# Reordering the tail of the attention/router pipeline, with spare payload buffers for the expert scatters

A Trainium2 kernel in raw Bass, reviewed for correctness before it was run.

## The reference

~~~python
import numpy as np
import jax
import jax.numpy as jnp
def _softmax(x, axis=-1):
    return jax.nn.softmax(x, axis=axis)
def _gelu(x):
    return jax.nn.gelu(x, approximate=True)
def _silu(x):
    return jax.nn.silu(x)
def _sigmoid(x):
    return jax.nn.sigmoid(x)
def _layernorm(x, axis=-1, eps=1e-05):
    m = jnp.mean(x, axis=axis, keepdims=True)
    v = jnp.var(x, axis=axis, keepdims=True)
    return (x - m) / jnp.sqrt(v + eps)
def _scatter_add(tgt, idx, src, axis=0):
    return tgt.at[idx].add(src)
def _segment_sum(src, seg, n):
    return jax.ops.segment_sum(src, seg, n)
kernel_name = 'mk_flamingo_gated_d1_seqx_r8_78bc29'
def setup_inputs(seed: int=0):
    np.random.seed(seed)
    _w = jnp.asarray
    def _rec_inputs():
        import jax
        import jax.numpy as jnp
        _rk = jax.random.key(seed)
        x = -0.000125 + 0.9999 * jax.random.normal(jax.random.fold_in(_rk, 1), (4, 512, 128), jnp.float32)
        _lenS = 512 - jax.random.randint(jax.random.fold_in(_rk, 7), (4,), 0, max(1, 512 // 4) + 1, jnp.int32)
        _lenS2 = 77 - jax.random.randint(jax.random.fold_in(_rk, 8), (4,), 0, max(1, 77 // 4) + 1, jnp.int32)
        _ctx_768P = jax.random.normal(jax.random.fold_in(_rk, 11), (4, 16, 96), jnp.float32)
        _ctx_768c = jax.random.dirichlet(jax.random.fold_in(_rk, 511), 0.3 * jnp.ones((16,), jnp.float32), (4, 77))
        _ctx_768t = jnp.einsum('bsk,bkd->bsd', _ctx_768c, _ctx_768P)
        _ctx_768t = _ctx_768t * jax.lax.rsqrt(jnp.mean(jnp.square(_ctx_768t)) + 1e-12) * 0.953939
        ctx_768 = 0.00272024 + 0.999456 * (_ctx_768t + 0.3 * jax.random.normal(jax.random.fold_in(_rk, 611), (4, 77, 96), jnp.float32))
        _g = jax.random.normal(jax.random.fold_in(_rk, 9001), (2, 1), jnp.float32)
        _g = jnp.sign(_g) * jnp.maximum(jnp.abs(_g), 1.0) + (_g == 0) * 1.0
        g_xattn = _g[0]
        g_ffn = _g[1]
        return (x, ctx_768, g_xattn, g_ffn)
    x, ctx_768, g_xattn, g_ffn = _rec_inputs()
    def _L0_xattn_setup():
        import jax, jax.numpy as jnp
        import numpy as np
        QUERY_DIM = 128
        CONTEXT_DIM = 96
        HEADS = 8
        DIM_HEAD = 64
        INNER = HEADS * DIM_HEAD
        key = jax.random.key(seed)
        ks = jax.random.split(key, 7)
        B, S, L = (8, 512, 77)
        x = jax.random.normal(ks[0], (B, S, QUERY_DIM), dtype=jnp.float32)
        context = jax.random.normal(ks[1], (B, L, CONTEXT_DIM), dtype=jnp.float32)
        Wq = jax.random.normal(ks[2], (QUERY_DIM, INNER), dtype=jnp.float32) * QUERY_DIM ** (-0.5)
        Wk = jax.random.normal(ks[3], (CONTEXT_DIM, INNER), dtype=jnp.float32) * CONTEXT_DIM ** (-0.5)
        Wv = jax.random.normal(ks[4], (CONTEXT_DIM, INNER), dtype=jnp.float32) * CONTEXT_DIM ** (-0.5)
        Wo = jax.random.normal(ks[5], (INNER, QUERY_DIM), dtype=jnp.float32) * INNER ** (-0.5)
        bo = jax.random.normal(ks[6], (QUERY_DIM,), dtype=jnp.float32) * 0.01
        return {'x': x, 'context': context, 'Wq': Wq, 'Wk': Wk, 'Wv': Wv, 'Wo': Wo, 'bo': bo}
    _L0_xattn_all = _L0_xattn_setup()
    _L0_xattn_in = {k: v for k, v in _L0_xattn_all.items() if k in ('Wq', 'Wk', 'Wv', 'Wo', 'bo')}
    del _L0_xattn_all
    def _L0_ffn_setup():
        import jax, jax.numpy as jnp
        import numpy as np
        B, S, D, E, F = (2, 256, 128, 8, 512)
        key = jax.random.key(seed)
        ks = jax.random.split(key, 4)
        return {'hidden_states': jax.random.normal(ks[0], (B, S, D), dtype=jnp.float32), 'Wr': jax.random.normal(ks[1], (D, E), dtype=jnp.float32) * (1.0 / np.sqrt(D)), 'W1': jax.random.normal(ks[2], (E, D, F), dtype=jnp.float32) * (1.0 / np.sqrt(D)), 'b1': jnp.zeros((E, F), dtype=jnp.float32), 'W2': jax.random.normal(ks[3], (E, F, D), dtype=jnp.float32) * (1.0 / np.sqrt(F)), 'b2': jnp.zeros((E, D), dtype=jnp.float32)}
    _L0_ffn_all = _L0_ffn_setup()
    _L0_ffn_in = {k: v for k, v in _L0_ffn_all.items() if k in ('Wr', 'W1', 'b1', 'W2', 'b2')}
    del _L0_ffn_all
    return {'x': x, 'ctx_768': ctx_768, 'g_xattn': g_xattn, 'g_ffn': g_ffn, 'L0_xattn_Wq': _L0_xattn_in['Wq'], 'L0_xattn_Wk': _L0_xattn_in['Wk'], 'L0_xattn_Wv': _L0_xattn_in['Wv'], 'L0_xattn_Wo': _L0_xattn_in['Wo'], 'L0_xattn_bo': _L0_xattn_in['bo'], 'L0_ffn_Wr': _L0_ffn_in['Wr'], 'L0_ffn_W1': _L0_ffn_in['W1'], 'L0_ffn_b1': _L0_ffn_in['b1'], 'L0_ffn_W2': _L0_ffn_in['W2'], 'L0_ffn_b2': _L0_ffn_in['b2']}
def reference(x, ctx_768, g_xattn, g_ffn, L0_xattn_Wq, L0_xattn_Wk, L0_xattn_Wv, L0_xattn_Wo, L0_xattn_bo, L0_ffn_Wr, L0_ffn_W1, L0_ffn_b1, L0_ffn_W2, L0_ffn_b2):
    import jax
    import jax.numpy as jnp
    def _L0_xattn_ref(x, context, Wq, Wk, Wv, Wo, bo):
        import jax, jax.numpy as jnp
        import numpy as np
        QUERY_DIM = 128
        CONTEXT_DIM = 96
        HEADS = 8
        DIM_HEAD = 64
        INNER = HEADS * DIM_HEAD
        B, S, _ = x.shape
        L = context.shape[1]
        scale = DIM_HEAD ** (-0.5)
        q = (x @ Wq).reshape(B, S, HEADS, DIM_HEAD).transpose(0, 2, 1, 3)
        k = (context @ Wk).reshape(B, L, HEADS, DIM_HEAD).transpose(0, 2, 1, 3)
        v = (context @ Wv).reshape(B, L, HEADS, DIM_HEAD).transpose(0, 2, 1, 3)
        attn = jnp.einsum('bhsd,bhld->bhsl', q, k) * scale
        attn = jax.nn.softmax(attn, axis=-1)
        out = jnp.einsum('bhsl,bhld->bhsd', attn, v)
        out = out.transpose(0, 2, 1, 3).reshape(B, S, INNER)
        return out @ Wo + bo
    def _L0_ffn_ref(hidden_states, Wr, W1, b1, W2, b2):
        import jax, jax.numpy as jnp
        import numpy as np
        B, S, D, E, F = (2, 256, 128, 8, 512)
        b, s, d = hidden_states.shape
        e = Wr.shape[1]
        x = hidden_states.reshape(b * s, d)
        router_logits = x @ Wr
        router_probs = jax.nn.softmax(router_logits, axis=-1)
        expert_idx = jnp.argmax(router_probs, axis=-1)
        p_max = jnp.max(router_probs, axis=-1, keepdims=True)
        def expert_mlp(w1, bb1, w2, bb2):
            h = jax.nn.gelu(x @ w1 + bb1, approximate=False)
            return h @ w2 + bb2
        outs = jax.vmap(expert_mlp)(W1, b1, W2, b2)
        onehot = jax.nn.one_hot(expert_idx, e, dtype=x.dtype)
        next_states = jnp.einsum('te,etd->td', onehot, outs)
        out = p_max * next_states
        return out.reshape(b, s, d)
    x = x + jnp.tanh(g_xattn[0]) * _L0_xattn_ref(_layernorm(x, axis=-1), ctx_768, L0_xattn_Wq, L0_xattn_Wk, L0_xattn_Wv, L0_xattn_Wo, L0_xattn_bo)
    x = x + jnp.tanh(g_ffn[0]) * _L0_ffn_ref(_layernorm(x, axis=-1), L0_ffn_Wr, L0_ffn_W1, L0_ffn_b1, L0_ffn_W2, L0_ffn_b2)
    return x
_drawn_inputs = setup_inputs
def setup_inputs(seed=0):
    import zlib
    import numpy as np
    out = dict(_drawn_inputs(seed))
    spreads = {'L0_ffn_b1': (0.0, 0.354), 'L0_ffn_b2': (0.0, 0.1)}
    factors = {'L0_xattn_bo': 3.489}
    for name, (base, spread) in spreads.items():
        noise = np.random.default_rng([zlib.crc32(name.encode()), seed]).standard_normal(out[name].shape)
        drawn = base * np.exp(spread * noise) if base else spread * noise
        out[name] = jnp.asarray(drawn.astype(out[name].dtype))
    for name, factor in factors.items():
        out[name] = (out[name] * factor).astype(out[name].dtype)
    return out
~~~

## The kernel before

This version passed the check below.

Parts that the change does not touch are left out, as marked.

~~~python
from contextlib import ExitStack
import concourse.bass as bass
from concourse import mybir
F32 = mybir.dt.float32
BF16 = mybir.dt.bfloat16
I32 = mybir.dt.int32
ALU = mybir.AluOpType
ACT = mybir.ActivationFunctionType
AX = mybir.AxisListType.X
P = 128
EPS = 1e-5
def flamingo_block(nc, x, ctx_t, g_xattn, g_ffn, Wq_t, Wk_t, Wv_t, Wo, bo, Wr, W1b1, W2, b2, out):
    B, S, D = x.shape
    C, _, L = ctx_t.shape
    INNER = Wq_t.shape[0]
    DH = 64
    H = INNER // DH
    E, F, _ = W2.shape
    assert W1b1.shape == (E, P, F + F // P)
    T = B * S // P
    NPAIR = T // 2
    PAIRS_PER_BATCH = S // P // 2
    HC = INNER // P
    HPC = P // DH
    FC = F // P
    HL = H * L
    HALF = HL // 2
    NCH = -(-HL // P)
    LASTC = HL - (NCH - 1) * P
    BL = B * L
    SCALE = float(DH) ** -0.5
    NTOK = B * S
    REGION = NTOK
    NJ = T + E - 1
    ROW = D + 4
    MEAN, RSTD, GATE, TOKEN = D, D + 1, D + 2, D + 3
    NW = 6
    DROP = float(2 * NTOK)
    assert D == P and HPC == 2 and HC * D == 512 and LASTC < P
    x_rows = x.rearrange("b s d -> (b s) d")
    out_rows = out.rearrange("b s d -> (b s) d")
    x_tiles = x_rows.rearrange("(t p) d -> p t d", p=P)
    scratch = nc.dram_tensor("expert_rows", [E * REGION, ROW], F32, kind="Internal").ap()
    with ExitStack() as es:
        def sb(name, shape, dt=F32):
            return es.enter_context(nc.sbuf_tensor(name, shape, dt))
        def sem(name):
            return es.enter_context(nc.semaphore(name))
# ... lines 49 to 55 left out
        A = sb("A", [P, B * HL])
# ... lines 57 to 78 left out
        stats1 = sb("stats1", [P, T, 6])
        mv1 = sb("mv1", [P, T, 2])
        rstd1 = sb("rstd1", [P, T])
        xn = sb("xn", [P, 2, D])
        xnT = sb("xnT", [P, 2, P])
        negmax = sb("negmax", [P, 2, H])
        expsum = sb("expsum", [P, 2, H])
        rsum = sb("rsum", [P, 2, H])
        probs = sb("probs", [P, 2, HL + 1])
        probsT = sb("probsT", [P, 2, NCH, P])
        rows = sb("rows", [P, T, ROW])
        stats2 = sb("stats2", [P, 2, 6])
        mv2 = sb("mv2", [P, 2, 2])
        var2 = sb("var2", [P, 2])
        xn2 = sb("xn2", [P, 2, D])
        eps = sb("eps", [P, 2])
        minus_half = sb("minus_half", [P, T])
        xn2T = sb("xn2T", [P, 2, P])
        neg_lmax = sb("neg_lmax", [P, 2])
        below_max = sb("below_max", [P, 2, E])
        is_max = sb("is_max", [P, 2, E])
        first_max = sb("first_max", [P, 2])
        onehot = sb("onehot", [P, 2, E], BF16)
        running = sb("running", [P, T + 1, E], BF16)
        lexp = sb("lexp", [P, 2, E])
        lsum = sb("lsum", [P, 2])
        place = sb("place", [P, 2, E])
        LAST = 2
        place_i = sb("place_i", [P, LAST + 2], I32)
        payload = sb("payload", [P, LAST + 2, ROW])
        cnt = sb("cnt", [P, E])
        above = sb("above", [P, E, T])
        ntiles = sb("ntiles", [P, E])
        cum_in = sb("cum_in", [P, E])
        deltas = sb("deltas", [P, 3, E - 1])
        passed = sb("passed", [P, NJ, E - 1])
        picked = sb("picked", [P, 3, NJ, E - 1])
        pick = sb("pick", [P, 3, NJ])
        wanted = sb("wanted", [P, NJ])
        first_free = sb("first_free", [P, 1])
        last_start = sb("last_start", [P, NJ])
        start = sb("start", [P, NJ])
        low = sb("low", [P, NJ])
        high = sb("high", [P, NJ])
        not_below = sb("not_below", [P, NJ])
        own = sb("own", [P, NJ])
        where_i = sb("where_i", [P, 2, NJ], I32)
        w2_at_i = sb("w2_at_i", [P, NJ], I32)
        b2_at_i = sb("b2_at_i", [P, NJ], I32)
        drop = sb("drop", [P, NJ])
        erows = sb("erows", [P, NW, ROW])
        exn = sb("exn", [P, 2, D])
        exT = sb("exT", [P, 2, P])
        w1_sb = sb("w1_sb", [P, NW, F + FC])
        hbias = sb("hbias", [P, 2, FC, P])
# ... lines 134 to 138 left out
        BOUNDED = "the plan keeps every tile inside its expert's region and experts between 0 and E - 1"
        bank = es.enter_context(nc.psum_tensor("bank", [P, 8, 512], F32))
        PT0, PT1, ATT, MISC = 4, 5, 6, 7
        ctx_in, wq_in, wk_in, wv_in, wo_in = (sem(n) for n in ("ctx_in", "wq_in", "wk_in", "wv_in", "wo_in"))
        x_in = [sem(f"x_in{b}") for b in range(B)]
# ... lines 144 to 166 left out
        payload_ready = sem2("payload_ready")
        scattered = sem2("scattered")
        cnt_ready, plan_step = sem("cnt_ready"), sem("plan_step")
        erows_in, w1_in = semk("erows_in"), semk("w1_in")
# ... lines 171 to 173 left out
        HPB = H // HPC
        k_side = [("qk", i, i, ("dve", "act")[i % 2]) for i in range(HPC)]
        k_side += [("A", h, (2 + h) % 8, ("dve", "act")[h % 2]) for h in range(H)]
        v_side = [("vo", i, 4 + i, "dve") for i in range(HPC)]
        v_side += [("vwT", h, (PT0, PT1, ATT, MISC, PT0, MISC, ATT, MISC)[h], "dve") for h in range(H)]
        v_side += [("vw_last", 0, ATT, "dve")]
        v_side += [("vw", b, (MISC, PT0, PT1, MISC)[b], ("dve", "act")[b % 2]) for b in range(B)]
        groups = k_side + v_side
        def emptied(eng, n):
            who = groups[n][3]
            count = sum(1 for g in groups[:n + 1] if g[3] == who)
            eng.wait_ge(setup_act if who == "act" else setup_dve, count)
        def group(what, index):
            return next(n for n, g in enumerate(groups) if g[:2] == (what, index))
        LATE = group("vwT", 5)
        def last_in_bank(b, before):
            return max((n for n, g in enumerate(groups[:before]) if g[2] == b), default=None)
        def empty(eng, src_bank, what, i):
            act = eng is nc.scalar
            def copy(dst, src, scale=None):
                if act:
                    return nc.scalar.activation(dst, src, ACT.Copy, scale=1.0 if scale is None else scale)
# ... lines 196 to 214 left out
        LOOP = (4, NPAIR - 2)
        def pairs(eng, pair):
            for j in range(LOOP[0]):
                pair(j)
            with eng.Fori(*LOOP) as j:
                pair(j)
            pair(NPAIR - 2)
            pair(NPAIR - 1)
        def runs(j, lag=0, ahead=0):
            return not isinstance(j, int) or (j >= lag and j + ahead < NPAIR)
        def normalise_x(dve, p, first=False):
            if not first:
                dve.wait_ge(xT_ready, p)
            for i in range(2):
# ... lines 229 to 256 left out
        def normalise_x2(dve, r):
# ... lines 258 to 262 left out
            nc.vector.tensor_copy(rows[:, bass.ds(2 * r, 2), MEAN:RSTD + 1], mv2[:, :, :]).then_inc(stats_in_rows, 1)
        def copy_x2T(dve, r):
            dve.wait_ge(x2T_ready, r + 1)
            nc.vector.tensor_copy(xn2T[:, :, :].rearrange("p i k -> p (i k)"), bank[:, MISC, 0:2 * P]).then_inc(xn2T_ready, 1)
# ... lines 267 to 270 left out
        def router_logits():
            return bank[:, MISC, 0:2 * E].rearrange("p (i e) -> p i e", i=2)
        def max_logit(dve, r):
            dve.wait_ge(logits_ready, r + 1)
            nc.vector.tensor_reduce(neg_lmax[:, :], router_logits(), AX, ALU.max, negate=True).then_inc(neg_lmax_ready, 1)
        def subtract_max(dve, r):
            dve.wait_ge(neg_lmax_ready, r + 1)
            if not (isinstance(r, int) and r < 1):
                dve.wait_ge(lexp_ready, r)
            nc.vector.tensor_tensor(below_max[:, :, :], router_logits(), by_token(neg_lmax[:, :]), ALU.add).then_inc(below_ready, 1)
        def mark_maxima(dve, r):
            dve.wait_ge(below_ready, r + 1)
            nc.vector.scalar_tensor_tensor(is_max[:, :, :], below_max[:, :, :], 0.0, by_expert(rev[:, :]),
                                           ALU.is_equal, ALU.mult).then_inc(marks_ready, 1)
        def first_maximum(dve, r):
            dve.wait_ge(marks_ready, r + 1)
            nc.vector.tensor_reduce(first_max[:, :], is_max[:, :, :], AX, ALU.max).then_inc(first_ready, 1)
        def mark_expert(dve, r):
            dve.wait_ge(first_ready, r + 1)
            nc.vector.tensor_tensor(onehot[:, :, :], by_expert(rev[:, :]), by_token(first_max[:, :]), ALU.is_equal)\
                .then_inc(onehot_ready, 1)
        def count_tokens(dve, r, i):
            dve.wait_ge(running_ready[0], r + 1) if i else dve.wait_ge(onehot_ready, r + 1)
            nc.vector.tensor_tensor(one(2 * r + i + 1, 0, E)(running), one(2 * r + i, 0, E)(running),
                                    onehot[:, i, :], ALU.add).then_inc(running_ready[i], 1)
        def own_rank(dve, r, b=MISC):
            dve.wait_ge(rank_ready, r + 1)
            nc.vector.tensor_tensor(place[:, :, :], bank[:, b, 0:2 * E].rearrange("p (i e) -> p i e", i=2),
                                    onehot[:, :, :], ALU.mult).then_inc(rank_read, 1)
        def sum_exps(dve, r):
            dve.wait_ge(lexp_ready, r + 1)
            nc.vector.reduce_sum(lsum[:, :], lexp[:, :, :], AX).then_inc(lsum_ready, 1)
        def gate(dve, r):
            dve.wait_ge(lsum_ready, r + 1)
            nc.vector.reciprocal(rows[:, bass.ds(2 * r, 2), GATE:GATE + 1], lsum[:, :].unsqueeze(2)).then_inc(gate_ready, 1)
        def send_payload(dve, r, i, buf=0):
            if not (isinstance(r, int) and r < 1 or buf == LAST):
                dve.wait_ge(scattered[i], 16 * r)
            dve.wait_ge(rank_read, r + 1)
            nc.vector.tensor_reduce(place_i[:, buf + i:buf + i + 1], place[:, i, :], AX, ALU.max)
            dve.wait_ge(gate_ready, r + 1)
            dve.wait_ge(stats_in_rows, r + 1)
            nc.vector.tensor_copy(payload[:, buf + i, :], one(2 * r + i, 0, ROW)(rows)).then_inc(payload_ready[i], 1)
        def slots(eng, slot, table=None, lag=0):
            def three(j, k, q, n=3):
                at = [None] * n
                skip = lag if isinstance(j, int) and j < lag else 0
                if table is not None:
                    _, at[skip:] = nc.values_load_multi_w_load_instructions(
                        table[0:1, bass.ds(j + skip - lag, n - skip)], engines=[eng.engine], min_val=0,
                        max_val=table_end[table.name], skip_runtime_bounds_check_because=BOUNDED)
                for i in range(n):
                    slot(j + i, (k + i) % NW, q + (k + i) // NW, at[i])
            def peeled(lo, hi):
                for j in range(lo, hi, 3):
                    three(j, j % NW, j // NW, min(3, hi - j))
            peeled(0, NW + 1)
            with eng.Fori(1, (NJ - 4) // NW) as q:
                for k in range(1, NW + 1, 3):
                    three(NW * q + k, k, q)
            peeled((NJ - 4) // NW * NW + 1, NJ)
        block = es.enter_context(nc.Block())
        @block.sync
        def _(sp):
            per = S // P
# ... lines 336 to 371 left out
            for i in range(2):
                sp.wait_ge(scattered[i], 16 * NPAIR)
            load_rows(0, rows_at[0])
            for k in range(1, NW):
# ... lines 376 to 383 left out
        def _(pool):
# ... lines 385 to 418 left out
            def invert_std(r):
# ... lines 420 to 423 left out
                nc.gpsimd.tensor_tensor(mv2[:, :, 1:2], var2[:, :].unsqueeze(2), minus_half[:, 0:2].unsqueeze(2), ALU.pow)\
                    .then_inc(rstd2_ready, 1)
            def scatter(i, placed, buf=0):
                fixed_wait(pool)
                pool.wait_ge(payload_ready[i], placed)
                nc.gpsimd.indirect_dma_start(scratch, bass.IndirectOffsetOnAxis(place_i[:, buf + i:buf + i + 1], 0),
                                             payload[:, buf + i, :], None,
                                             bounds_check=E * REGION - 1, oob_is_err=False)\
                    .then_inc(scattered[i], 16)
            def pair(j, placed):
                normalise(j, 0)
                if runs(j, lag=3):
                    scatter(0, placed)
                normalise(j, 1)
                if runs(j, lag=1):
                    invert_std(j - 1)
                if runs(j, lag=3):
                    scatter(1, placed)
                if isinstance(j, int) and j == 1:
                    pool.wait_ge(b2_in, 16)
                    pool.wait_ge(tanh_ready, 1)
                    nc.gpsimd.tensor_tensor(b2_bc[:, :], b2_bc[:, :], tg[:, 1:2].to_broadcast([P, E * D]), ALU.mult)\
                        .then_inc(b2_scaled, 1)
            pool.wait_ge(pads_out, 16 * E)
            for j in range(LOOP[0]):
                pair(j, j - 2)
            with pool.Fori(LOOP[0] - 2, LOOP[1] - 2) as placed:
                pair(placed + 2, placed)
            pair(NPAIR - 2, NPAIR - 4)
            pair(NPAIR - 1, NPAIR - 3)
            invert_std(NPAIR - 1)
            for i in range(2):
                scatter(i, NPAIR - 2)
            for i in range(2):
                scatter(i, NPAIR - 1)
            for i in range(2):
                scatter(i, NPAIR, LAST)
            def store(k, uses):
                fixed_wait(pool)
                pool.wait_ge(eout_ready[k], uses)
                nc.gpsimd.indirect_dma_start(out_rows, bass.IndirectOffsetOnAxis(token_i[:, k:k + 1], 0),
                                             eout[:, k, :], None, bounds_check=NTOK - 1, oob_is_err=False)\
                    .then_inc(stored[k], 16)
            with pool.Fori(1, NJ // NW + 1) as uses:
                for k in range(NW):
                    store(k, uses)
            for k in range(NJ % NW):
                store(k, NJ // NW + 1)
            for k in range(NW):
                pool.wait_ge(stored[k], 16 * len(range(k, NJ, NW)))
        @block.scalar
        def _(act):
            act.dma_start(wqT[:, :, :], Wq_t.rearrange("(c p) d -> p c d", p=P)).then_inc(wq_in, 16)
            act.dma_start(gates[:, 0:1], g_xattn.rearrange("(o g) -> o g", o=1).partition_broadcast(P)).then_inc(gates_in, 16)
            act.dma_start(gates[:, 1:2], g_ffn.rearrange("(o g) -> o g", o=1).partition_broadcast(P)).then_inc(gates_in, 16)
            act.dma_start(bo_row[:, :], bo.rearrange("(o d) -> o d", o=1)).then_inc(bo_in, 16)
            act.dma_start(wr_sb[:, :], Wr).then_inc(wr_in, 16)
            act.wait_ge(gates_in, 32)
            nc.scalar.activation(tg[:, :], gates[:, :], ACT.Tanh).then_inc(tanh_ready, 1)
            def exps(p, s):
                act.wait_ge(max_ready[s], p + 1)
                if not (isinstance(p, int) and p < 1):
                    act.wait_ge(pT_ready[s], p)
                for h in range(H):
# ... lines 488 to 491 left out
            def copy_probsT(p, s):
                act.wait_ge(pT_ready[s], p + 1)
                nc.scalar.activation(probsT[:, s, 0:NCH - 1, :].rearrange("p c k -> p (c k)"),
                                     bank[:, PT0, :], ACT.Copy)
                nc.scalar.activation(probsT[0:LASTC + 1, s, NCH - 1, :], bank[0:LASTC + 1, PT1, 0:P], ACT.Copy)\
                    .then_inc(probsT_ready[s], 1)
            def router_exps(r):
                act.wait_ge(below_ready, r + 1)
                if not (isinstance(r, int) and r < 1):
                    act.wait_ge(lsum_ready, r)
                nc.scalar.activation(lexp[:, :, :].rearrange("p i e -> p (i e)"),
                                     below_max[:, :, :].rearrange("p i e -> p (i e)"), ACT.Exp).then_inc(lexp_ready, 1)
            def pair(j):
                exps(j, 1)
                if isinstance(j, int) and j == 1:
                    empty_groups(LATE, len(groups))
                copy_probsT(j, 0)
# ... lines 509 to 521 left out
            pairs(act, pair)
            router_exps(NPAIR - 2)
            router_exps(NPAIR - 1)
            nc.scalar.activation(gelu_warm[:, :], ident[:, 0:1], ACT.Gelu)
            def copy_rowsT(k, uses):
                act.wait_ge(exT_psum[k], uses)
                if k < 2 and isinstance(uses, int) and uses < 2:
                    pass
                else:
                    act.wait_ge(h_ready[(k - 2) % NW], uses - (k < 2))
                nc.scalar.activation(exT[:, k % 2, :], bank[:, k % 2, 0:P], ACT.Copy).then_inc(exT_ready[k], 1)
            def gelu(k, uses):
                act.wait_ge(hbias_ready[k], uses)
                if not (k < 2 and isinstance(uses, int) and uses < 2):
                    act.wait_ge(y_ready[(k - 2) % NW], uses - (k < 2))
                nc.scalar.activation(hid[:, k % 2, :, :].rearrange("p c k -> p (c k)"),
                                     hbias[:, k % 2, :, :].rearrange("p c k -> p (c k)"), ACT.Gelu)\
                    .then_inc(hid_ready[k], 1)
            def slot(j, k, q, _):
                if not isinstance(j, int) or j + 2 < NJ:
                    copy_rowsT((k + 2) % NW, q + 1 + (k + 2) // NW)
                if not isinstance(j, int) or j + 1 < NJ:
                    gelu((k + 1) % NW, q + 1 + (k + 1) // NW)
            copy_rowsT(0, 1)
# ... lines 546 to 549 left out
        def _(pe):
            def setup(lo, hi):
                for n in range(lo, hi):
# ... lines 553 to 555 left out
                    if what in ("qk", "vo"):
                        pe.wait_ge(wk_in if what == "qk" else wv_in, 16)
                        pe.wait_ge(wq_in if what == "qk" else wo_in, 16)
                        w, m = (wkT, wqT) if what == "qk" else (wvT, wo_sb)
                        at = i * DH
# ... lines 561 to 577 left out
                    step.then_inc(setup_ready, 1)
            def transpose_x(p, guard=None):
                pe.wait_ge(xn_ready, p + 1)
                if guard is not None:
# ... lines 582 to 605 left out
            def attend(p, s):
# ... lines 607 to 612 left out
                else:
                    pe.wait_ge(resid_ready[1 - s], p + s)
                if isinstance(p, int) and p == PAIRS_PER_BATCH and s == 0:
                    emptied(pe, group("vw", B - 2))
                    emptied(pe, group("vw", B - 1))
                for c in range(NCH):
                    k = P if c < NCH - 1 else LASTC + 1
                    step = nc.tensor.matmul(bank[:, ATT, 0:D], probsT[0:k, s, c, :],
                                            vw[0:k, bass.ds(p // PAIRS_PER_BATCH, 1), c, :].rearrange("p o d -> p (o d)"),
# ... lines 622 to 629 left out
            def router(r):
# ... lines 631 to 634 left out
                step.then_inc(logits_ready, 1)
            def ranks(r, b=MISC):
                pe.wait_ge(onehot_ready, r + 1)
                pe.wait_ge(running_ready[0], r + 1)
# ... lines 639 to 645 left out
            def pair(j):
                if runs(j, ahead=1):
                    scores(j + 1, 0)
                if runs(j, lag=2):
                    transpose_x2(j - 2, (rank_read, j - 2) if runs(j, lag=3) else (xnT_ready, j + 2))
                transpose_probs(j, 0)
                if runs(j, lag=1):
# ... lines 653 to 657 left out
                if runs(j, ahead=2):
                    if isinstance(j, int) and j < 2:
                        emptied(pe, last_in_bank(MISC, (LATE, len(groups))[j]))
                    transpose_x(j + 2, (below_ready, j - 1) if runs(j, lag=2) else (xnT_ready, j + 2))
                transpose_probs(j, 1)
                if isinstance(j, int) and j < 1:
                    pe.wait_ge(xnT_ready, 3)
                    setup(LATE, group("vw", 1))
# ... lines 666 to 668 left out
                if runs(j, lag=2):
                    if runs(j, ahead=2):
                        pe.wait_ge(xnT_ready, j + 3)
                    ranks(j - 2)
            def warm_up(n):
                for _ in range(n):
                    nc.tensor.matmul(bank[:, 0, :], ones_bf[:, :], ones_bf[:, :].unsqueeze(1).to_broadcast([P, 4, P]),
                                     start=True, stop=True)
            pe.wait_ge(memsets, 1)
            warm_up(14)
            pe.wait_ge(consts, CONSTS)
            setup(0, len(k_side))
            emptied(pe, last_in_bank(MISC, len(k_side)))
            transpose_x(0)
            setup(len(k_side), len(k_side) + 1)
            for b in range(4):
                emptied(pe, last_in_bank(b, len(k_side)))
            emptied(pe, group("A", H - 1))
            emptied(pe, group("A", H - 2))
            scores(0, 0)
            setup(len(k_side) + 1, len(k_side) + HPC)
            scores(0, 1)
            transpose_x(1, (xnT_ready, 1))
            in_misc = group("vwT", 3)
            setup(len(k_side) + HPC, in_misc)
            pe.wait_ge(xnT_ready, 2)
            setup(in_misc, LATE)
            pairs(pe, pair)
            r = NPAIR - 1
            attend(r, 1)
            transpose_x2(r - 1, (rank_read, r - 1))
            router(r - 1)
            transpose_x2(r, (below_ready, r))
            router(r)
            ranks(r - 1, PT0)
            ranks(r)
            pe.wait_ge(running_ready[1], NPAIR)
            nc.tensor.matmul(bank[:, PT1, 0:E], ones_bf[:, :], running[:, T, :], start=True, stop=True).then_inc(cnt_ready, 1)
            warm_up(25)
            def transpose_rows(k, uses):
                pe.wait_ge(exn_ready[k], uses)
                if not (k < 2 and isinstance(uses, int) and uses < 2):
                    pe.wait_ge(exT_ready[(k - 2) % NW], uses - (k < 2))
                nc.tensor.transpose(bank[:, k % 2, 0:P], exn[:, k % 2, :], ident[:, :]).then_inc(exT_psum[k], 1)
            def hidden(k, uses):
                pe.wait_ge(exT_ready[k], uses)
                pe.wait_ge(w1_in[k], 16 * uses)
                if not (k < 2 and isinstance(uses, int) and uses < 2):
                    pe.wait_ge(hbias_ready[(k - 2) % NW], uses - (k < 2))
                for c in range(FC):
                    step = nc.tensor.matmul(bank[:, 2 + k % 2, c * P:(c + 1) * P], w1_sb[:, k, c * P:(c + 1) * P],
                                            exT[:, k % 2, :], start=True, stop=True)
                step.then_inc(h_ready[k], 1)
            def outputs(k, uses, w2_at):
                pe.wait_ge(hid_ready[k], uses)
                if not (k < 2 and isinstance(uses, int) and uses < 2):
                    pe.wait_ge(ybias_ready[(k - 2) % NW], uses - (k < 2))
                for c in range(FC):
                    step = nc.tensor.matmul(bank[:, 4 + k % 2, 0:D], hid[:, k % 2, c, :],
                                            w2_sb[:, bass.ds(w2_at + c * D, D)], start=c == 0, stop=c == FC - 1)
                step.then_inc(y_ready[k], 1)
            pe.wait_ge(w2_in, 16)
# ... lines 731 to 734 left out
            def slot(j, k, q, w2_at):
                if not isinstance(j, int) or j + 2 < NJ:
                    transpose_rows((k + 2) % NW, q + 1 + (k + 2) // NW)
                if not isinstance(j, int) or j + 1 < NJ:
                    hidden((k + 1) % NW, q + 1 + (k + 1) // NW)
                outputs(k, q + 1, w2_at)
            slots(pe, slot, w2_at_i)
        @block.vector
        def _(dve):
            def statistics(t):
                nc.vector.bn_stats(stats1[:, t, :], x_sb[:, t, :]).then_inc(stats1_ready, 1)
            def aggregate(lo, hi):
# ... lines 747 to 749 left out
                dve.wait_ge(mv1_ready, hi)
                nc.vector.tensor_scalar(rstd1[:, lo:hi].unsqueeze(2), mv1[:, lo:hi, 1:2], EPS, None, ALU.add)\
                    .then_inc(var1_ready, 1)
            def empty_group(g):
                dve.wait_ge(setup_ready, g + 1)
                empty(nc.vector, groups[g][2], *groups[g][:2]).then_inc(setup_dve, 1)
            TB = S // P
# ... lines 757 to 762 left out
            for n, g in enumerate(k_dve):
                empty_group(g)
                if n == 1:
                    dve.wait_ge(rstd1_ready, 1)
                    normalise_x(dve, 0, True)
                if n >= 1 and n < B:
                    dve.wait_ge(x_in[n], 16)
                    for t in range(n * TB, (n + 1) * TB):
# ... lines 771 to 786 left out
            nc.vector.tensor_scalar(bo4[:, :, :], bo_row[:, :].unsqueeze(1).to_broadcast([1, B, D]), tg[0:1, 0:1],
                                    None, ALU.mult).then_inc(bo4_ready, 1)
            dve.wait_ge(rstd1_ready, 2)
            dve.wait_ge(consts, CONSTS)
            def pair(j):
                if runs(j, lag=1):
                    residual(dve, j - 1, 0)
                if runs(j, lag=3):
                    own_rank(dve, j - 3)
                if runs(j, lag=1):
                    residual_stats(dve, j - 1, 0)
# ... lines 798 to 801 left out
                if runs(j, lag=3):
                    gate(dve, j - 3)
                    send_payload(dve, j - 3, 0)
                invert_sums(dve, j, 1)
                if runs(j, lag=2):
                    copy_x2T(dve, j - 2)
                if runs(j, ahead=2):
                    normalise_x(dve, j + 2)
                if runs(j, lag=3):
                    send_payload(dve, j - 3, 1)
                if runs(j, lag=1):
                    residual(dve, j - 1, 1)
                if runs(j, lag=2):
                    max_logit(dve, j - 2)
                if runs(j, lag=1):
                    residual_stats(dve, j - 1, 1)
                if runs(j, lag=2):
                    subtract_max(dve, j - 2)
                if runs(j, lag=1):
                    aggregate_x2(dve, j - 1)
                if runs(j, lag=2):
                    mark_maxima(dve, j - 2)
                if runs(j, ahead=1):
                    head_max(dve, j + 1, 1)
                if runs(j, lag=2):
                    first_maximum(dve, j - 2)
                if runs(j, ahead=2):
                    copy_xT(dve, j + 2)
                if isinstance(j, int) and j < 1:
                    for g in range(LATE, len(groups)):
                        if groups[g][3] == "dve":
                            empty_group(g)
                if runs(j, ahead=1):
                    invert_sums(dve, j + 1, 0)
                if runs(j, lag=2):
                    mark_expert(dve, j - 2)
                    count_tokens(dve, j - 2, 0)
                    count_tokens(dve, j - 2, 1)
                if runs(j, lag=1):
                    normalise_x2(dve, j - 1)
            pairs(dve, pair)
            r = NPAIR - 1
            residual(dve, r, 0)
            own_rank(dve, r - 2)
            residual_stats(dve, r, 0)
            sum_exps(dve, r - 2)
            residual(dve, r, 1)
            gate(dve, r - 2)
            residual_stats(dve, r, 1)
            copy_x2T(dve, r - 1)
            aggregate_x2(dve, r)
            for i in range(2):
                send_payload(dve, r - 2, i)
            max_logit(dve, r - 1)
            subtract_max(dve, r - 1)
            normalise_x2(dve, r)
            mark_maxima(dve, r - 1)
            first_maximum(dve, r - 1)
            mark_expert(dve, r - 1)
            copy_x2T(dve, r)
            count_tokens(dve, r - 1, 0)
            count_tokens(dve, r - 1, 1)
            max_logit(dve, r)
            own_rank(dve, r - 1, PT0)
            subtract_max(dve, r)
            sum_exps(dve, r - 1)
            gate(dve, r - 1)
            mark_maxima(dve, r)
            send_payload(dve, r - 1, 0)
            first_maximum(dve, r)
            mark_expert(dve, r)
            send_payload(dve, r - 1, 1)
            count_tokens(dve, r, 0)
            count_tokens(dve, r, 1)
            sum_exps(dve, r)
            own_rank(dve, r)
            gate(dve, r)
            send_payload(dve, r, 0, LAST)
            steps = [0]
            def plan(step):
                step.then_inc(plan_step, 1)
                steps[0] += 1
            def need():
                dve.wait_ge(plan_step, steps[0])
            dve.wait_ge(cnt_ready, 1)
            plan(nc.vector.tensor_tensor(above[:, :, :], bank[:, PT1, 0:E].unsqueeze(2).to_broadcast([P, E, T]),
                                         tile_edge[:, :].unsqueeze(1).to_broadcast([P, E, T]), ALU.is_gt))
            plan(nc.vector.tensor_copy(cnt[:, :], bank[:, PT1, 0:E]))
            send_payload(dve, r, 1, LAST)
            need()
            plan(nc.vector.reduce_sum(ntiles[:, :], above[:, :, :], AX))
            plan(nc.vector.tensor_copy(deltas[:, 0, :], ones8[:, 0:E - 1]))
            plan(nc.vector.tensor_tensor(deltas[:, 2, :], cnt[:, 1:E], cnt[:, 0:E - 1], ALU.subtract))
            need()
            plan(nc.vector.tensor_tensor_scan(cum_in[:, :], ones8[:, :], ntiles[:, :], 0.0, ALU.mult, ALU.add))
            plan(nc.vector.tensor_scalar(deltas[:, 1, :], ntiles[:, 0:E - 1], float(P), None, ALU.mult))
            plan(nc.vector.tensor_scalar(first_free[:, :], cnt[:, 0:1], float(-P), None, ALU.add))
            need()
            plan(nc.vector.tensor_tensor(passed[:, :, :], tile_no[:, :].unsqueeze(2).to_broadcast([P, NJ, E - 1]),
# ... lines 901 to 907 left out
            expert, first_row, count_change = pick[:, 0, :], pick[:, 1, :], pick[:, 2, :]
            plan(nc.vector.tensor_scalar(where_i[:, 1, :], expert, float(P), None, ALU.mult))
            assert steps[0] == EXPERTS_PLANNED
            plan(nc.vector.tensor_scalar(last_start[:, :], count_change, first_free[:, :], 0.0, ALU.add, ALU.max))
# ... lines 912 to 916 left out
            assert steps[0] == ROWS_PLANNED
            plan(nc.vector.tensor_scalar(w2_at_i[:, :], expert, float(FC * D), None, ALU.mult))
            plan(nc.vector.tensor_scalar(b2_at_i[:, :], expert, float(D), None, ALU.mult))
            plan(nc.vector.tensor_tensor(low[:, :], wanted[:, :], start[:, :], ALU.subtract))
            plan(nc.vector.scalar_tensor_tensor(high[:, :], count_change, cnt[:, 0:1], start[:, :], ALU.add, ALU.subtract))
            need()
            plan(nc.vector.tensor_scalar(not_below[:, :], low[:, :], part_no[:, :], None, ALU.is_le))
            need()
            plan(nc.vector.scalar_tensor_tensor(own[:, :], high[:, :], part_no[:, :], not_below[:, :], ALU.is_gt, ALU.mult))
# ... lines 926 to 929 left out
            def normalise_rows(k, uses):
                dve.wait_ge(erows_in[k], 16 * uses)
                if not (k < 2 and isinstance(uses, int) and uses < 2):
                    dve.wait_ge(exT_psum[(k - 2) % NW], uses - (k < 2))
                nc.vector.tensor_scalar(exn[:, k % 2, :], erows[:, k, 0:D], erows[:, k, MEAN:MEAN + 1], erows[:, k, RSTD:RSTD + 1],
                                        ALU.subtract, ALU.mult).then_inc(exn_ready[k], 1)
            def add_b1(k, uses):
                dve.wait_ge(h_ready[k], uses)
                if not (k < 2 and isinstance(uses, int) and uses < 2):
                    dve.wait_ge(hid_ready[(k - 2) % NW], uses - (k < 2))
                nc.vector.tensor_tensor(hbias[:, k % 2, :, :], bank[:, 2 + k % 2, :].rearrange("p (c k) -> p c k", c=FC),
                                        w1_sb[:, k, F:F + FC].unsqueeze(2).to_broadcast([P, FC, P]),
                                        ALU.add).then_inc(hbias_ready[k], 1)
            def finish(j, k, uses, b2_at):
                if not (isinstance(uses, int) and uses < 2):
                    dve.wait_ge(stored[k], 16 * (uses - 1))
                nc.vector.tensor_scalar(token_i[:, k:k + 1], erows[:, k, TOKEN:TOKEN + 1], drop[:, bass.ds(j, 1)], None,
                                        ALU.add)
                dve.wait_ge(y_ready[k], uses)
# ... lines 949 to 953 left out
            def slot(j, k, q, b2_at):
                whole = not isinstance(j, int)
                if whole or j >= 1:
                    finish(j - 1, (k - 1) % NW, q + 1 - (k < 1), b2_at)
                if whole or j + 3 < NJ:
                    normalise_rows((k + 3) % NW, q + 1 + (k + 3) // NW)
                if whole or j + 1 < NJ:
# ... lines 961 to 970 left out
EXPERTS_PLANNED = 12
ROWS_PLANNED = 16
PLAN_STEPS = 23
CONSTS = 14
_INS = ['x', 'ctx_t', 'g_xattn', 'g_ffn', 'Wq_t', 'Wk_t', 'Wv_t', 'L0_xattn_Wo', 'L0_xattn_bo',
        'L0_ffn_Wr', 'W1b1', 'L0_ffn_W2', 'L0_ffn_b2']
_OUTS = [((4, 512, 128), 'float32')]
def kernel(**inputs):
# ... lines 979 to 991 left out
    for name in _INS:
        a = _np.ascontiguousarray(laid[name])
        arrays[f"in_{name}_dram"] = a
        args.append(nc.dram_tensor(f"in_{name}_dram", a.shape, _mybir.dt.from_np(a.dtype), kind="ExternalInput").ap())
    for i, (shape, dtype) in enumerate(_OUTS):
        dt = _mybir.dt.from_np(_np.dtype(dtype))
        args.append(nc.dram_tensor(f"out_{i}_dram", shape, dt, kind="ExternalOutput").ap())
# ... lines 999 to 1003 left out
~~~

## The change

The change shortens the drain after the last token pair. Pair NPAIR-3 gets its own spare payload and index buffers, so its rows can be scattered without waiting for buffers 0 and 1 to come free. Pair NPAIR-2 then reuses buffers 0 and 1 and waits only for the scatter of pair NPAIR-4, their last user. On the tensor engine the ranks of pair NPAIR-2 move ahead of the last router matmul, and the vector engine's tail is reordered to match.

~~~diff
--- before.py
+++ after.py
@@ -102,9 +102,9 @@
         running = sb("running", [P, T + 1, E], BF16)
         lexp = sb("lexp", [P, 2, E])
         lsum = sb("lsum", [P, 2])
         place = sb("place", [P, 2, E])
-        LAST = 2
+        SPARE, LAST = 2, 4
         place_i = sb("place_i", [P, LAST + 2], I32)
         payload = sb("payload", [P, LAST + 2, ROW])
         cnt = sb("cnt", [P, E])
         above = sb("above", [P, E, T])
@@ -302,11 +302,11 @@
             nc.vector.reduce_sum(lsum[:, :], lexp[:, :, :], AX).then_inc(lsum_ready, 1)
         def gate(dve, r):
             dve.wait_ge(lsum_ready, r + 1)
             nc.vector.reciprocal(rows[:, bass.ds(2 * r, 2), GATE:GATE + 1], lsum[:, :].unsqueeze(2)).then_inc(gate_ready, 1)
-        def send_payload(dve, r, i, buf=0):
-            if not (isinstance(r, int) and r < 1 or buf == LAST):
-                dve.wait_ge(scattered[i], 16 * r)
+        def send_payload(dve, r, i, buf=0, left=None):
+            if buf == 0 and not (isinstance(r, int) and r < 1):
+                dve.wait_ge(scattered[i], 16 * (r if left is None else left))
             dve.wait_ge(rank_read, r + 1)
             nc.vector.tensor_reduce(place_i[:, buf + i:buf + i + 1], place[:, i, :], AX, ALU.max)
             dve.wait_ge(gate_ready, r + 1)
             dve.wait_ge(stats_in_rows, r + 1)
@@ -450,11 +450,11 @@
             with pool.Fori(LOOP[0] - 2, LOOP[1] - 2) as placed:
                 pair(placed + 2, placed)
             pair(NPAIR - 2, NPAIR - 4)
             pair(NPAIR - 1, NPAIR - 3)
+            for i in range(2):
+                scatter(i, NPAIR - 2, SPARE)
             invert_std(NPAIR - 1)
-            for i in range(2):
-                scatter(i, NPAIR - 2)
             for i in range(2):
                 scatter(i, NPAIR - 1)
             for i in range(2):
                 scatter(i, NPAIR, LAST)
@@ -698,10 +698,10 @@
             attend(r, 1)
             transpose_x2(r - 1, (rank_read, r - 1))
             router(r - 1)
             transpose_x2(r, (below_ready, r))
+            ranks(r - 1, PT0)
             router(r)
-            ranks(r - 1, PT0)
             ranks(r)
             pe.wait_ge(running_ready[1], NPAIR)
             nc.tensor.matmul(bank[:, PT1, 0:E], ones_bf[:, :], running[:, T, :], start=True, stop=True).then_inc(cnt_ready, 1)
             warm_up(25)
@@ -844,34 +844,34 @@
             residual(dve, r, 0)
             own_rank(dve, r - 2)
             residual_stats(dve, r, 0)
             sum_exps(dve, r - 2)
+            gate(dve, r - 2)
+            for i in range(2):
+                send_payload(dve, r - 2, i, SPARE)
             residual(dve, r, 1)
-            gate(dve, r - 2)
+            copy_x2T(dve, r - 1)
             residual_stats(dve, r, 1)
-            copy_x2T(dve, r - 1)
             aggregate_x2(dve, r)
-            for i in range(2):
-                send_payload(dve, r - 2, i)
             max_logit(dve, r - 1)
             subtract_max(dve, r - 1)
+            mark_maxima(dve, r - 1)
             normalise_x2(dve, r)
-            mark_maxima(dve, r - 1)
             first_maximum(dve, r - 1)
             mark_expert(dve, r - 1)
             copy_x2T(dve, r)
             count_tokens(dve, r - 1, 0)
             count_tokens(dve, r - 1, 1)
-            max_logit(dve, r)
-            own_rank(dve, r - 1, PT0)
-            subtract_max(dve, r)
             sum_exps(dve, r - 1)
             gate(dve, r - 1)
+            own_rank(dve, r - 1, PT0)
+            for i in range(2):
+                send_payload(dve, r - 1, i, left=r - 2)
+            max_logit(dve, r)
+            subtract_max(dve, r)
             mark_maxima(dve, r)
-            send_payload(dve, r - 1, 0)
             first_maximum(dve, r)
             mark_expert(dve, r)
-            send_payload(dve, r - 1, 1)
             count_tokens(dve, r, 0)
             count_tokens(dve, r, 1)
             sum_exps(dve, r)
             own_rank(dve, r)
~~~

## The check

The check is the build for the chip, then a run in the instruction-level simulator with its race detector on. The run must end, and the outputs must be finite and agree with the reference within bounds. The ways it can end:

A. it passes
B. a data race: two accesses to the same memory (SBUF, PSUM or DRAM) that nothing orders, a PSUM bank conflict among them
C. a semaphore race: a wait that different increments can meet, or an increment or clear that is not ordered with a wait and can change what the wait sees
D. deadlock or hang: instructions wait on each other for ever, whether the build finds the cycle, the simulator stops, or the run times out
E. NaN or inf turns up in an output or on the way
F. wrong values: finite, but they differ from the reference by more than the check allows
G. a read of memory that was never written or still holds another tile's data, or an access out of bounds
H. the build refuses the kernel: no space, an operand or instruction that the hardware rules do not allow, or a check of the builder such as low-precision accumulation
I. the chip stops the program with an error

## The review, before the run

Numbers: NPAIR = 8 and the tail has r = 7. The tail sends pairs 5 (SPARE), 6 (buffers 0/1) and 7 (LAST).

**Semaphore `scattered[i]` (least trusted).** Every scatter of half i adds 16, whichever buffer it reads.
- Before, `send_payload(r)` waited for `16 * r` before it raised `payload_ready[i]`, and scatter r needs that raise. So no later scatter of half i could be in flight at any intermediate wait. The LAST scatter could overlap the one before it, but the only later wait is `sp.wait_ge(scattered[i], 16 * NPAIR)`, which is the full total.
- Now `send_payload(dve, r - 2, i, SPARE)` skips the wait, so `scatter(i, NPAIR - 2, SPARE)` needs only `payload_ready[i] >= 6`. The last wait on the vector engine before that was for 64, in `send_payload(4, i)`. Scatters 5 (pair 4, buffer i) and 6 (pair 5, SPARE) can therefore be in flight together on one semaphore.
- `send_payload(dve, r - 1, i, left=r - 2)` then waits for 16 * 5 = 80, meaning "scatter 5 has read buffer i". From 64, six engines finishing both scatters and four finishing only scatter 5 add 12 + 4 = 16. The count reads 80 while six engines still owe scatter 5.
- The vector engine would then overwrite `place_i[:, i]` and `payload[:, i, :]` under a live DMA. The Trainium skill's page "DMA: Bandwidth & Descriptors" describes this hazard: completion increments come per engine, and two DMAs in flight on one semaphore can fill an earlier count. It asks for one semaphore per in-flight slot.
- No visible line orders scatter 6 after scatter 5's completion. Pool program order only orders issue. `fixed_wait(pool)` is not shown, but it takes no pair or buffer and also serves `store`, so it is unlikely to order them. A detector that treats same-queue DMA completions as FIFO would let this through.

**Buffers.** `place_i` and `payload` have LAST + 2 = 6 slots: 0/1, SPARE 2/3, LAST 4/5. SPARE and LAST are each used once, so they need no reuse wait. The payload growth is 2 * 132 * 4 = 1056 bytes per partition, which is small.

**`payload_ready` counts.** Pairs 5, 6 and 7 raise it to 6, 7 and 8. Pool waits for 6 with SPARE, 7 with buffer 0, and 8 with LAST, so values and buffers match.

**Deadlock.**
- Pool now runs the SPARE scatters before `invert_std(7)`. Their payload comes before `aggregate_x2(7)` and `normalise_x2(7)` on the vector engine, so there is no cycle.
- PE `ranks(6, PT0)` needs `mark_expert(6)` and `count_tokens(6, 0)`. `count_tokens(6, 0)` follows `copy_x2T(7)`, which needs only `transpose_x2(7)`, earlier on PE.
- `router(7)` needs `xn2T_ready >= 8`, which is already sent by then. `max_logit(7)` now follows `own_rank(6, PT0)`, which needs only `ranks(6)`.
- `sum_exps(6)` needs `router_exps(6)`, whose waits are `below_ready >= 7` and `lsum_ready >= 6`. Both come earlier.

**PSUM.**
- PT0 is free for `ranks(6)`: the visible chain runs through `copy_probsT` and `attend(7, 1)`, as before.
- `router(7)` writes MISC after `copy_x2T(7)` has read it.
- `ranks(7)` writes MISC only after `onehot_ready >= 8`, which follows `subtract_max(7)`.
- While DVE reads PT0, PE writes only MISC.

**Reused SBUF.**
- `onehot`: `mark_expert(7)` follows `own_rank(6)`, which saw `rank_ready >= 7`, so PE has finished with pair 6's marks.
- `xn2T`: `copy_x2T(7)` follows `max_logit(6)`, which saw `router(6)` finish.
- `below_max`: `subtract_max(7)` waits for `lexp_ready >= 7`.
- `place` and `lsum`: their overwrites follow their reads in DVE order, with the vector engine's own wait for `neg_lmax_ready` in between.
- `rows`: `gate_ready` and `stats_in_rows` are still awaited.

**Numerics and DRAM.** The arithmetic is unchanged. Scatters overlapping in `scratch` already occurred between the two halves.

The doubt left is whether the detector accepts the wait for 80. The kernel otherwise keeps one DMA semaphore per slot (`x_in[b]`, `erows_in[k]`, `stored[k]`), which suggests it would not.

A 0.24, B 0.07, C 0.62, D 0.03, E 0.01, F 0.01, G 0.01, H 0.01, I 0.00

Forecast: C

## The result

The version failed with a semaphore race.

~~~text
SemaphoreRace: DVE (I-2964) waits for semaphore $173 scattered0 >= 80, which can be met by Pool (I-502) (incremented it to 80) and also by Pool (I-518) (incremented it to 96): on hardware the wait may pass after either.
~~~

## The repair

A later version passed the same check. Against the failing version:

~~~diff
--- before.py
+++ after.py
@@ -297,21 +297,21 @@
             dve.wait_ge(rank_ready, r + 1)
             nc.vector.tensor_tensor(place[:, :, :], bank[:, b, 0:2 * E].rearrange("p (i e) -> p i e", i=2),
                                     onehot[:, :, :], ALU.mult).then_inc(rank_read, 1)
         def sum_exps(dve, r):
             dve.wait_ge(lexp_ready, r + 1)
             nc.vector.reduce_sum(lsum[:, :], lexp[:, :, :], AX).then_inc(lsum_ready, 1)
         def gate(dve, r):
             dve.wait_ge(lsum_ready, r + 1)
             nc.vector.reciprocal(rows[:, bass.ds(2 * r, 2), GATE:GATE + 1], lsum[:, :].unsqueeze(2)).then_inc(gate_ready, 1)
-        def send_payload(dve, r, i, buf=0, left=None):
+        def send_payload(dve, r, i, buf=0):
             if buf == 0 and not (isinstance(r, int) and r < 1):
-                dve.wait_ge(scattered[i], 16 * (r if left is None else left))
+                dve.wait_ge(scattered[i], 16 * r)
             dve.wait_ge(rank_read, r + 1)
             nc.vector.tensor_reduce(place_i[:, buf + i:buf + i + 1], place[:, i, :], AX, ALU.max)
             dve.wait_ge(gate_ready, r + 1)
             dve.wait_ge(stats_in_rows, r + 1)
             nc.vector.tensor_copy(payload[:, buf + i, :], one(2 * r + i, 0, ROW)(rows)).then_inc(payload_ready[i], 1)
         def slots(eng, slot, table=None, lag=0):
             def three(j, k, q, n=3):
                 at = [None] * n
                 skip = lag if isinstance(j, int) and j < lag else 0
@@ -859,19 +859,19 @@
             first_maximum(dve, r - 1)
             mark_expert(dve, r - 1)
             copy_x2T(dve, r)
             count_tokens(dve, r - 1, 0)
             count_tokens(dve, r - 1, 1)
             sum_exps(dve, r - 1)
             gate(dve, r - 1)
             own_rank(dve, r - 1, PT0)
             for i in range(2):
-                send_payload(dve, r - 1, i, left=r - 2)
+                send_payload(dve, r - 1, i)
             max_logit(dve, r)
             subtract_max(dve, r)
             mark_maxima(dve, r)
             first_maximum(dve, r)
             mark_expert(dve, r)
             count_tokens(dve, r, 0)
             count_tokens(dve, r, 1)
             sum_exps(dve, r)
             own_rank(dve, r)
~~~

## Which parts matter

Each of these was run through the same check:

- only the part of the repair at lines 868 to 868 (from `send_payload(dve, r - 1, i, left=r - 2)`) of the failing version: passed the check

## Why

With B = 4 and S = 512, `T` is 16 and `NPAIR` is 8, so the tail has r = 7. Every scatter of half i adds 16 to `scattered[i]`, whichever buffer it reads.

**Which scatters make 80 and 96.** In `pair(j, placed)` on Pool, the scatter starts at j = 3 with placed = 1. It runs to `pair(NPAIR - 1, NPAIR - 3)`, where placed = 5. The fifth scatter of half 0 therefore sends pair 4 from buffer 0 and brings the count to 80. The sixth is `scatter(i, NPAIR - 2, SPARE)`. It sends pair 5 from the spare buffer and brings the count to 96. The tool's two increments, to 80 and to 96, match these two.

**Order of events.**
1. On the vector engine, `send_payload` for pair 4 waits for `scattered[i] >= 64` and raises `payload_ready[i]` to 5.
2. In the tail, `send_payload(dve, r - 2, i, SPARE)` has buf = 2, so `if buf == 0 and not (...)` skips the wait. It raises `payload_ready[i]` to 6.
3. Pool now has leave to issue the sixth scatter, with nothing in the printed code requiring the fifth to have finished.
4. `send_payload(dve, r - 1, i, left=r - 2)` waits for 16 * 5 = 80, meant as "the fifth scatter has left buffer i".

From 64, any sixteen single increments out of the thirty-two due satisfy that wait. Some may belong to the sixth scatter while the fifth still owes its own. That is the message: the wait can be met by either instruction. By the code `scattered[1]` is in the same position; the tool named only `scattered0`.

The version before had no such gap. Every intermediate `send_payload` waited for `16 * r`, the total of all scatters issued so far, before raising `payload_ready[i]`. Only the LAST scatter could overlap its predecessor, and the one printed wait after it, `sp.wait_ge(scattered[i], 16 * NPAIR)`, is for the full total.

**What repairs it.** The deciding line is the call, which becomes `send_payload(dve, r - 1, i)`. That change alone passed the check. `left` then defaults to None and the wait becomes 16 * 6 = 96. At that point six scatters of the half have been allowed, and the seventh needs the `payload_ready[i]` that follows this wait. Their full sum is 96, so the wait can pass only when the fifth and the sixth are both complete.

This is a cure and not a silencing: buffer i is certainly free at that point. Its price is that pair 6 now also waits for the spare-buffer scatter, which its buffer does not need.

The repair's edits inside `send_payload`, which drop the `left` parameter and its conditional, only remove dead code. The spare buffers, the earlier SPARE scatter, the moved `ranks(r - 1, PT0)` and the new vector order all remain in the passing part, so none of them needed undoing.

A separate completion semaphore for the spare scatters could keep the earlier reuse of buffer i; the final wait for `16 * NPAIR` would then have to be split between the two semaphores, or it would never be met. It is not run.

The evidence does not settle how often the two scatters really overlap, nor how much time the wait for 96 costs.

## On a chip

Yes, it could: the Trainium skill's page "DMA: Bandwidth & Descriptors" says a DMA's completion arrives as separate increments from up to 16 engines, and that a later DMA on the same semaphore can fill an earlier one's count. The vector engine could then overwrite `payload[:, i, :]` while the fifth scatter still reads it, so that pair 6's rows go out in place of pair 4's. No chip run is shown, and whether the timing of this tail would expose it is not known.

## The review in hindsight

The review was right in cause and letter. The step that decided it was to ask what each wait on `scattered[i]` had guaranteed before the change. The old wait for `16 * r` covered everything issued, while the new code lets scatter 6 start after a wait for only 64. It then gave a concrete mix, "12 + 4 = 16", in which the count reads 80 while six engines still owe scatter 5. It also explained why the LAST overlap had been harmless, which separates the new case from an old one that looks like it.

One supporting argument was weak. The review took the kernel to "otherwise" keep one DMA semaphore per slot and read from that how the detector would judge. Yet `gates_in` is shared by two DMAs in the printed code, and it is safe because `act.wait_ge(gates_in, 32)` asks for the total. Coding style also says little about a detector. The count of what may be in flight at the wait carried the forecast by itself.

## What to carry to other kernels

When a change adds a spare buffer and lets a DMA start without the old wait, list every later wait on the shared completion semaphore and count the DMAs that may then be in flight. Check that each wait's value is the sum of all increments from DMAs that may be issued before the wait passes, unless the later DMAs can be issued only after the counted ones have finished; otherwise a smaller value can be filled by a later DMA's engines. Either wait for that full sum, as the repair here does, or follow the skill page's rule of one semaphore per in-flight slot.
